# Re-splitting the per-chunk key-value state across its two PSUM banks by chunk half, with a carry between the two prefix scans

A Trainium2 kernel in raw Bass, reviewed for correctness before it was run.

## The reference

~~~python
import numpy as np
import jax
import jax.numpy as jnp
def _softmax(x, axis=-1):
    return jax.nn.softmax(x, axis=axis)
def _gelu(x):
    return jax.nn.gelu(x, approximate=True)
def _silu(x):
    return jax.nn.silu(x)
def _sigmoid(x):
    return jax.nn.sigmoid(x)
def _layernorm(x, axis=-1, eps=1e-05):
    m = jnp.mean(x, axis=axis, keepdims=True)
    v = jnp.var(x, axis=axis, keepdims=True)
    return (x - m) / jnp.sqrt(v + eps)
def _scatter_add(tgt, idx, src, axis=0):
    return tgt.at[idx].add(src)
def _segment_sum(src, seg, n):
    return jax.ops.segment_sum(src, seg, n)
kernel_name = 'mk_seq_postln_d1_jaxref_r8_a4fd52'
def setup_inputs(seed: int=0):
    np.random.seed(seed)
    _w = jnp.asarray
    def _L0_attn_setup():
        import jax, jax.numpy as jnp
        import numpy as np
        NUM_HEADS = 16
        EPS = 1e-06
        CHUNK = 128
        key = jax.random.key(seed)
        ks = jax.random.split(key, 6)
        B, T, E = (4, 256, 128)
        s = 0.02
        x = jax.random.normal(ks[0], (B, T, E), jnp.float32)
        Wq = jax.random.normal(ks[1], (E, E), jnp.float32) * s
        Wk = jax.random.normal(ks[2], (E, E), jnp.float32) * s
        Wv = jax.random.normal(ks[3], (E, E), jnp.float32) * s
        Wp = jax.random.normal(ks[4], (E, E), jnp.float32) * s
        bp = jnp.zeros((E,), jnp.float32)
        return {'x': x, 'Wq': Wq, 'Wk': Wk, 'Wv': Wv, 'Wp': Wp, 'bp': bp}
    _L0_attn_in = _L0_attn_setup()
    def _L0_ffn_setup():
        import jax, jax.numpy as jnp
        import numpy as np
        DIM = 128
        def _reference_tuple_inner(x, W_r, W_k, W_v, mu_r, mu_k):
            B, T, C = x.shape
            x_prev = jnp.concatenate([jnp.zeros((B, 1, C), x.dtype), x[:, :-1, :]], axis=1)
            xr = mu_r * x + (1.0 - mu_r) * x_prev
            xk = mu_k * x + (1.0 - mu_k) * x_prev
            r = jax.nn.sigmoid(jnp.einsum('btc,dc->btd', xr, W_r))
            k = jnp.einsum('btc,dc->btd', xk, W_k)
            k_act = jnp.square(jax.nn.relu(k))
            out = r * jnp.einsum('btc,dc->btd', k_act, W_v)
            new_state = x[:, -1, :]
            return (out, new_state)
        key = jax.random.key(seed)
        ks = jax.random.split(key, 6)
        B, T, C = (8, 256, DIM)
        x = jax.random.normal(ks[0], (B, T, C), dtype=jnp.float32)
        s = 1.0 / np.sqrt(C)
        W_r = jax.random.uniform(ks[1], (C, C), jnp.float32, -s, s)
        W_k = jax.random.uniform(ks[2], (C, C), jnp.float32, -s, s)
        W_v = jax.random.uniform(ks[3], (C, C), jnp.float32, -s, s)
        mu_r = jax.random.uniform(ks[4], (C,), jnp.float32)
        mu_k = jax.random.uniform(ks[5], (C,), jnp.float32)
        return {'x': x, 'W_r': W_r, 'W_k': W_k, 'W_v': W_v, 'mu_r': mu_r, 'mu_k': mu_k}
    _L0_ffn_in = _L0_ffn_setup()
    _d = {'L0_attn_x': _L0_attn_in['x'], 'L0_attn_Wq': _L0_attn_in['Wq'], 'L0_attn_Wk': _L0_attn_in['Wk'], 'L0_attn_Wv': _L0_attn_in['Wv'], 'L0_attn_Wp': _L0_attn_in['Wp'], 'L0_attn_bp': _L0_attn_in['bp'], 'L0_ffn_W_r': _L0_ffn_in['W_r'], 'L0_ffn_W_k': _L0_ffn_in['W_k'], 'L0_ffn_W_v': _L0_ffn_in['W_v'], 'L0_ffn_mu_r': _L0_ffn_in['mu_r'], 'L0_ffn_mu_k': _L0_ffn_in['mu_k']}
    _x0 = _d['L0_attn_x']
    _d['L0_attn_x'] = jax.random.normal(jax.random.fold_in(jax.random.key(seed), 1), (16, 512, 128), dtype=_x0.dtype)
    del _x0
    return _d
def reference(L0_attn_x, L0_attn_Wq, L0_attn_Wk, L0_attn_Wv, L0_attn_Wp, L0_attn_bp, L0_ffn_W_r, L0_ffn_W_k, L0_ffn_W_v, L0_ffn_mu_r, L0_ffn_mu_k):
    def _L0_attn_ref(x, Wq, Wk, Wv, Wp, bp):
        import jax, jax.numpy as jnp
        import numpy as np
        NUM_HEADS = 16
        EPS = 1e-06
        CHUNK = 128
        B, T, E = x.shape
        H = NUM_HEADS
        D = E // H
        N = T // CHUNK
        q = x @ Wq.T
        k = x @ Wk.T
        v = x @ Wv.T
        def split_heads(t):
            return t.reshape(B, T, H, D).transpose(0, 2, 1, 3).reshape(B, H, N, CHUNK, D)
        phi_q = jax.nn.elu(split_heads(q)) + 1.0
        phi_k = jax.nn.elu(split_heads(k)) + 1.0
        vh = split_heads(v)
        kv = jnp.einsum('bhncd,bhnce->bhnde', phi_k, vh)
        zk = phi_k.sum(axis=3)
        S_prev = jnp.concatenate([jnp.zeros_like(kv[:, :, :1]), jnp.cumsum(kv, axis=2)[:, :, :-1]], axis=2)
        Z_prev = jnp.concatenate([jnp.zeros_like(zk[:, :, :1]), jnp.cumsum(zk, axis=2)[:, :, :-1]], axis=2)
        A = jnp.einsum('bhncd,bhnsd->bhncs', phi_q, phi_k)
        mask = jnp.tril(jnp.ones((CHUNK, CHUNK), bool))
        A = jnp.where(mask, A, 0.0)
        num = jnp.einsum('bhncs,bhnse->bhnce', A, vh) + jnp.einsum('bhncd,bhnde->bhnce', phi_q, S_prev)
        den = A.sum(-1) + jnp.einsum('bhncd,bhnd->bhnc', phi_q, Z_prev) + EPS
        y = num / den[..., None]
        y = y.reshape(B, H, T, D).transpose(0, 2, 1, 3).reshape(B, T, E)
        return y @ Wp.T + bp
    def _L0_ffn_ref(x, W_r, W_k, W_v, mu_r, mu_k):
        import jax, jax.numpy as jnp
        import numpy as np
        DIM = 128
        def _reference_tuple_inner(x, W_r, W_k, W_v, mu_r, mu_k):
            B, T, C = x.shape
            x_prev = jnp.concatenate([jnp.zeros((B, 1, C), x.dtype), x[:, :-1, :]], axis=1)
            xr = mu_r * x + (1.0 - mu_r) * x_prev
            xk = mu_k * x + (1.0 - mu_k) * x_prev
            r = jax.nn.sigmoid(jnp.einsum('btc,dc->btd', xr, W_r))
            k = jnp.einsum('btc,dc->btd', xk, W_k)
            k_act = jnp.square(jax.nn.relu(k))
            out = r * jnp.einsum('btc,dc->btd', k_act, W_v)
            new_state = x[:, -1, :]
            return (out, new_state)
        return _reference_tuple_inner(x, W_r, W_k, W_v, mu_r, mu_k)[0]
    x = L0_attn_x
    x = _layernorm(x + _L0_attn_ref(x, L0_attn_Wq, L0_attn_Wk, L0_attn_Wv, L0_attn_Wp, L0_attn_bp), axis=-1)
    x = _layernorm(x + _L0_ffn_ref(x, L0_ffn_W_r, L0_ffn_W_k, L0_ffn_W_v, L0_ffn_mu_r, L0_ffn_mu_k), axis=-1)
    return x
_drawn_inputs = setup_inputs
def setup_inputs(seed=0):
    import zlib
    import numpy as np
    out = dict(_drawn_inputs(seed))
    spreads = {'L0_attn_bp': (0.0, 0.1)}
    factors = {'L0_attn_Wq': 8.0,
     'L0_attn_Wk': 8.0,
     'L0_attn_Wv': 8.0,
     'L0_attn_Wp': 8.0,
     'L0_ffn_W_r': 3.154,
     'L0_ffn_mu_r': 6.231}
    for name, (base, spread) in spreads.items():
        noise = np.random.default_rng([zlib.crc32(name.encode()), seed]).standard_normal(out[name].shape)
        drawn = base * np.exp(spread * noise) if base else spread * noise
        out[name] = jnp.asarray(drawn.astype(out[name].dtype))
    for name, factor in factors.items():
        out[name] = (out[name] * factor).astype(out[name].dtype)
    return out
~~~

## The kernel before

This version passed the check below.

~~~python
import concourse.bass as bass
from concourse import mybir
from contextlib import ExitStack
F32 = mybir.dt.float32
ALU = mybir.AluOpType
ACT = mybir.ActivationFunctionType
def postln_block_kernel(nc, x, Wq, Wk, Wv, Wp, bp, W_r, W_k, W_v, mu_r, mu_k, out):
    B, T, E = x.shape
    H, D = 16, 8
    C = 32
    G = J = 4
    TT = T // E
    NB = E // C
    NCH = T // C
    V1 = D + 1
    GV = J * V1
    HV = H * V1
    LAST = 4
    DEN_EPS, LN_EPS = 1e-6, 1e-5
    DMA = 16
    assert E == 128 and H * D == E and T == TT * E and G * J == H
    with ExitStack() as ctx:
        def sb(name, shape):
            return ctx.enter_context(nc.sbuf_tensor(name, shape, F32))
        def ps(name, shape):
            return ctx.enter_context(nc.psum_tensor(name, shape, F32))
        def sem(name):
            return ctx.enter_context(nc.semaphore(name))
        ident = sb("ident", [E, E])
        causal = sb("causal", [E, C])
        head_of_group = sb("head_of_group", [E, J])
        state_mask = sb("state_mask", [E, GV])
        restart = sb("restart", [E, GV // 2, NCH])
        minus_half = sb("minus_half", [E, 2 * TT])
        bias_row = sb("bias_row", [E, E])
        mu = sb("mu", [E, 2])
        one_minus_mu = sb("one_minus_mu", [E, 2])
        w_in = sb("w_in", [E, 7, E])
        wp_in = sb("wp_in", [E, E])
        wT = sb("wT", [E, 7, E])
        WQ, WK, WV, WP, WR, WFK, WFV = range(7)
        MU_R, MU_K = range(2)
        x_sb = sb("x_sb", [E, 2, TT, E])
        xT = sb("xT", [E, T])
        e_z = sb("e_z", [E, 2, T])
        r_z = sb("r_z", [E, 2, T])
        phiT = sb("phiT", [E, 2, 2, T])
        q_by_j = sb("q_by_j", [E, J, T])
        q_bd = sb("q_bd", [E, H, T])
        k_tok = sb("k_tok", [E, TT, E])
        v_bd = sb("v_bd", [E, 2, TT, NB, HV])
        A_sb = sb("A_sb", [E, TT, H, C])
        state = sb("state", [E, 1 + GV * NCH])
        state_own = sb("state_own", [E, NCH - 1, GV])
        state_bd = sb("state_bd", [E, G, NCH - 1, GV])
        den = sb("den", [E, 2 * C])
        rden = sb("rden", [E, 2 * C])
        y = sb("y", [E, T])
        yT = sb("yT", [E, T])
        xb = sb("xb", [E, 2, TT, E])
        z1 = sb("z1", [E, TT, E])
        x1 = sb("x1", [E, 2, TT, E])
        x1T = sb("x1T", [E, T + 1])
        mu_x = sb("mu_x", [E, 2, T])
        mixed = sb("mixed", [E, 2, T])
        th = sb("th", [E, TT, E])
        k_relu = sb("k_relu", [E, T])
        k_act = sb("k_act", [E, T])
        rk = sb("rk", [E, TT, E])
        z2 = sb("z2", [E, TT, E])
        stats = sb("stats", [E, 2 * TT, 6])
        moments = sb("moments", [E, 5, 2 * TT])
        var = sb("var", [E, 2 * TT])
        rstd = sb("rstd", [E, 2 * TT])
        shift = sb("shift", [E, 2 * TT])
        o_sb = sb("o_sb", [E, 2, TT, E])
        pA = ps("pA", [E, 2, H, C])
        pZ = ps("pZ", [E, 2, T])
        pW = ps("pW", [E, 4, T])
        def tiles(bank):
            return pW[:, bank, :].rearrange("p (t f) -> p t f", t=TT)
        pXT, pX1T, pKT, pV, pWP, pF = pW[:, 0, :], pW[:, 0, :], tiles(0), tiles(1), tiles(2), tiles(3)
        pR, pK = pZ[:, 0, :].rearrange("p (t f) -> p t f", t=TT), pZ[:, 1, :]
        pAV = pW[:, 1:3, 0:2 * HV].rearrange("p k (t b n) -> p k t b n", t=2, b=NB)
        def w_ps_view(half):
            return pA[:, half, :, :].rearrange("p h c -> p (h c)").rearrange("p (k f) -> p k f", k=4)
        KVH = GV // 2 * NCH
        pKV = pZ[:, :, 0:KVH].rearrange("p k (n t b) -> p k t b n", t=TT, b=NB)
        IDENT_DONE = 2
        HEADS_DONE = 3 + 2 * (E // C)
        CONSTS = 8 + 5 * (E // C)
        Q_POOL, Q_ACT = H // 4, 3 * H // 4
        qkv_loaded, w_loaded, wp_permuted, pool_setup = sem("qkv_loaded"), sem("w_loaded"), sem("wp_permuted"), sem("pool_setup")
        w_ps, w_ready, dve_setup = sem("w_ps"), sem("w_ready"), sem("dve_setup")
        v_bd_zeroed, q_bd_zeroed, state_bd_zeroed = sem("v_bd_zeroed"), sem("q_bd_zeroed"), sem("state_bd_zeroed")
        x_in, out_done, q_bd_in, state_bd_in = sem("x_in"), sem("out_done"), sem("q_bd_in"), sem("state_bd_in")
        xT_ps, z_ps, v_ps, kT_ps, A_ps = sem("xT_ps"), sem("z_ps"), sem("v_ps"), sem("kT_ps"), sem("A_ps")
        av_ps, kv_ps, wp_ps, x1T_ps = sem("av_ps"), sem("kv_ps"), sem("wp_ps"), sem("x1T_ps")
        r_ps, k_ps, f_ps = sem("r_ps"), sem("k_ps"), sem("f_ps")
        xT_ready, z_read, v_ready, q_by_j_ready = sem("xT_ready"), sem("z_read"), sem("v_ready"), sem("q_by_j_ready")
        k_tok_ready, x1T_ready, th_ready = sem("k_tok_ready"), sem("x1T_ready"), sem("th_ready")
        relu_ready, o_ready = sem("relu_ready"), sem("o_ready")
        phi_ready, A_masked, den_ready = sem("phi_ready"), sem("A_masked"), sem("den_ready")
        rden_ready, y_ready, yT_ready, state_ready = sem("rden_ready"), sem("y_ready"), sem("yT_ready"), sem("state_ready")
        mixed_ready, z1_ready = sem("mixed_ready"), sem("z1_ready")
        stats1_ready, stats2_ready = sem("stats1_ready"), sem("stats2_ready")
        moments_ready, var_ready, shift_ready = sem("moments_ready"), sem("var_ready"), sem("shift_ready")
        x1_ready, rk_ready = sem("x1_ready"), sem("rk_ready")
        xb_ready, state_own_ready, k_act_ready = sem("xb_ready"), sem("state_own_ready"), sem("k_act_ready")
        z2_ready, rstd_ready = sem("z2_ready"), sem("rstd_ready")
        def wait(eng, s, value):
            if not isinstance(value, int) or value > 0:
                eng.wait_ge(s, value)
        def held(eng, value):
            if not isinstance(value, int):
                eng.compute_val(value)
            return value
        FIRST_LOOPED = LAST + 1
        LOOP_END = B - 1
        DRAINED = B + 1
        assert (LOOP_END - FIRST_LOOPED) % 2 == 0
        def all_steps(eng, step, last_steps):
            for i in range(FIRST_LOOPED):
                step(i, i % 2, lambda lag, i=i: 0 <= i - lag < B)
            with eng.Fori(0, (LOOP_END - FIRST_LOOPED) // 2) as pair:
                for k in range(2):
                    step(pair * 2 + (FIRST_LOOPED + k), (FIRST_LOOPED + k) % 2, lambda lag: True)
            for i in range(LOOP_END, DRAINED):
                step(i, i % 2, lambda lag, i=i: 0 <= i - lag < B)
            last_steps()
        FIRST, SECOND, BOTH = slice(0, TT), slice(TT, 2 * TT), slice(0, 2 * TT)
        LAST_ROUNDS = {(B - 2, 1): B - 2, (B - 3, 2): B - 1, (B - 1, 1): B, (B - 2, 2): B + 1, (B - 1, 2): B + 2}
        def round_of(n, norm):
            return LAST_ROUNDS.get((n, norm), n + norm - 1) if isinstance(n, int) else n + (norm - 1)
        block = ctx.enter_context(nc.Block())
        @block.sync
        def _(sp):
            weights = tuple(enumerate((Wq, Wk, Wv, Wp, W_r, W_k, W_v)))
            sp.dma_start(x_sb[:, 0, :, :], x[0, :, :].rearrange("(t p) f -> p t f", p=E)).then_inc(x_in, DMA)
            for k, w in weights[:3]:
                sp.dma_start(w_in[:, k, :], w[:, :]).then_inc(qkv_loaded, DMA)
            for k, w in weights[3:]:
                sp.dma_start(w_in[:, k, :], w[:, :]).then_inc(w_loaded, DMA)
            sp.dma_start(bias_row[:, :], bp.rearrange("(a f) -> a f", a=1).broadcast_to([E, E])).then_inc(w_loaded, DMA)
            sp.dma_start(mu[:, 0:1], mu_r.rearrange("(f a) -> f a", a=1)).then_inc(w_loaded, DMA)
            sp.dma_start(mu[:, 1:2], mu_k.rearrange("(f a) -> f a", a=1)).then_inc(w_loaded, DMA)
            def store(n, par):
                row, done, stored = held(sp, n), held(sp, n + 1), held(sp, DMA * n)
                held(sp, n * (T * E) * 4)
                wait(sp, out_done, stored)
                sp.wait_ge(o_ready, done)
                sp.dma_start(out[row, :, :].rearrange("(t p) f -> p t f", p=E),
                             o_sb[:, par, :, :]).then_inc(out_done, DMA)
            def step(i, par, live):
                if live(1):
                    n, own = held(sp, i - 1), held(sp, i)
                    if not live(2):
                        sp.wait_ge(state_bd_zeroed, 1)
                    wait(sp, av_ps, n)
                    sp.wait_ge(state_own_ready, own)
                    for g in range(G):
                        sp.dma_start(state_bd[C * g:C * g + C, g, :, :],
                                     state_own[C * g:C * g + C, :, :]).then_inc(state_bd_in, DMA)
                if live(4):
                    store(i - 4, par)
                if live(-1):
                    n, used = held(sp, i + 1), held(sp, i)
                    held(sp, (i + 1) * (T * E) * 4)
                    wait(sp, xb_ready, used)
                    wait(sp, xT_ps, n)
                    sp.dma_start(x_sb[:, (par + 1) % 2, :, :],
                                 x[n, :, :].rearrange("(t p) f -> p t f", p=E)).then_inc(x_in, DMA)
                if live(0):
                    used, ready = held(sp, TT * i), held(sp, i + 1)
                    if not live(1):
                        sp.wait_ge(q_bd_zeroed, 3)
                    wait(sp, A_ps, used)
                    sp.wait_ge(q_by_j_ready, ready)
                    for g in range(G):
                        sp.dma_start(q_bd[C * g:C * g + C, J * g:J * g + J, :],
                                     q_by_j[C * g:C * g + C, :, :]).then_inc(q_bd_in, DMA)
            def last_steps():
                for n in range(B - 3, B):
                    store(n, n % 2)
            all_steps(sp, step, last_steps)
            sp.wait_ge(out_done, DMA * B)
        @block.gpsimd
        def _(pool):
            done = [0]
            def alone(ins):
                done[0] += 1
                ins.then_inc(pool_setup, 1)
                pool.wait_ge(pool_setup, done[0])
            def select(t, rows, compare, fill, base, pattern, step):
                alone(nc.gpsimd.affine_select(out=t[rows, :], in_=t[rows, :], compare_op=compare, fill=fill,
                                              base=base, pattern=pattern, channel_multiplier=step))
            quadrants = [slice(C * q, C * q + C) for q in range(E // C)]
            alone(nc.gpsimd.memset(ident[:, :], 0.0))
            select(ident, slice(0, E), ALU.not_equal, 1.0, 0, [[-1, E]], 1)
            alone(nc.gpsimd.memset(head_of_group[:, :], 1.0))
            for rows in quadrants:
                select(head_of_group, rows, ALU.is_ge, 0.0, 0, [[-D, J]], 1)
                select(head_of_group, rows, ALU.is_ge, 0.0, D - 1, [[D, J]], -1)
            assert done[0] == HEADS_DONE
            nc.gpsimd.memset(q_bd[:, 0:Q_POOL, :], 0.0).then_inc(q_bd_zeroed, 1)
            alone(nc.gpsimd.memset(state_mask[:, :], 1.0))
            for rows in quadrants:
                select(state_mask, rows, ALU.is_ge, 0.0, 0, [[-D, J], [0, V1]], 1)
                select(state_mask, rows, ALU.is_ge, 0.0, D - 1, [[D, J], [0, V1]], -1)
            alone(nc.gpsimd.memset(causal[:, :], 1.0))
            for rows in quadrants:
                select(causal, rows, ALU.is_ge, 0.0, 0, [[1, C]], -1)
            alone(nc.gpsimd.memset(minus_half[:, :], -0.5))
            alone(nc.gpsimd.memset(restart[:, :, :], 1.0))
            alone(nc.gpsimd.memset(restart[:, :, 0:1], 0.0))
            assert done[0] == CONSTS
            def second_residual(n, p):
                pool.wait_ge(rk_ready, n + 1)
                wait(pool, o_ready, n)
                nc.gpsimd.tensor_tensor(z2[:, :, :], rk[:, :, :], x1[:, p, :, :], ALU.add).then_inc(z2_ready, 1)
            def inverse_deviation(m, cols, first_used, second_used):
                pool.wait_ge(var_ready, m + 1)
                wait(pool, x1_ready, first_used)
                wait(pool, o_ready, second_used)
                nc.gpsimd.tensor_tensor(rstd[:, cols], var[:, cols], minus_half[:, cols],
                                        ALU.pow).then_inc(rstd_ready, 1)
            def step(i, par, live):
                if live(4):
                    second_residual(i - 4, par)
                if live(3):
                    inverse_deviation(i - 3, BOTH if live(4) else FIRST, i - 3, i - 4)
                if live(1):
                    n = i - 1
                    if not live(2):
                        pool.wait_ge(w_loaded, 7 * DMA)
                    pool.wait_ge(state_ready, 2 * (n + 1))
                    wait(pool, state_bd_in, G * DMA * n)
                    nc.gpsimd.tensor_tensor(state_own[:, :, :],
                                            state[:, 0:GV * NCH].rearrange("p (n c) -> p c n", c=NCH)[:, 1:NCH, :],
                                            state_mask[:, :].unsqueeze(1).broadcast_to([E, NCH - 1, GV]),
                                            ALU.mult).then_inc(state_own_ready, 1)
                if live(1):
                    n, p = i - 1, (par - 1) % 2
                    pool.wait_ge(xT_ps, n + 1)
                    wait(pool, z1_ready, n - 1)
                    nc.gpsimd.tensor_tensor(xb[:, p, :, :], x_sb[:, p, :, :],
                                            bias_row[:, :].unsqueeze(1).broadcast_to([E, TT, E]),
                                            ALU.add).then_inc(xb_ready, 1)
                if live(3):
                    n = i - 3
                    pool.wait_ge(relu_ready, n + 1)
                    wait(pool, f_ps, n)
                    nc.gpsimd.tensor_tensor(k_act[:, :], k_relu[:, :], k_relu[:, :], ALU.mult).then_inc(k_act_ready, 1)
            def last_steps():
                second_residual(B - 3, (B - 3) % 2)
                inverse_deviation(round_of(B - 2, 1), FIRST, B - 2, 0)
                inverse_deviation(round_of(B - 3, 2), SECOND, 0, B - 3)
                inverse_deviation(round_of(B - 1, 1), FIRST, B - 1, 0)
                inverse_deviation(round_of(B - 2, 2), SECOND, 0, B - 2)
                inverse_deviation(round_of(B - 1, 2), SECOND, 0, B - 1)
            all_steps(pool, step, last_steps)
        @block.scalar
        def _(act):
            act.wait_ge(pool_setup, IDENT_DONE)
            nc.scalar.activation(q_bd[:, Q_POOL:Q_ACT, :], ident[:, 0:1].unsqueeze(2).broadcast_to([E, Q_ACT - Q_POOL, T]),
                                 ACT.Copy, scale=0.0).then_inc(q_bd_zeroed, 1)
            def second_norm(n, par):
                act.wait_ge(shift_ready, round_of(n, 2) + 1)
                wait(act, out_done, DMA * (n - 1))
                for t in range(TT):
                    last = nc.scalar.activation(o_sb[:, par, t, :], z2[:, t, :], ACT.Identity,
                                                bias=shift[:, TT + t:TT + t + 1], scale=rstd[:, TT + t:TT + t + 1])
                last.then_inc(o_ready, 1)
            def mix_input_k(n):
                act.wait_ge(x1T_ps, n + 1)
                wait(act, mixed_ready, 2 * n)
                nc.scalar.activation(x1T[:, 1:T + 1], pX1T, ACT.Copy)
                nc.scalar.activation(mu_x[:, MU_K, :], pX1T, ACT.Copy, scale=mu[:, MU_K:MU_K + 1]).then_inc(x1T_ready, 1)
            def mix_input_r():
                nc.scalar.activation(mu_x[:, MU_R, :], pX1T, ACT.Copy, scale=mu[:, MU_R:MU_R + 1]).then_inc(x1T_ready, 1)
            def gates(n):
                act.wait_ge(k_ps, n + 1)
                wait(act, k_act_ready, n)
                nc.scalar.activation(k_relu[:, :], pK, ACT.Relu).then_inc(relu_ready, 1)
                act.wait_ge(r_ps, n + 1)
                wait(act, rk_ready, n)
                nc.scalar.activation(th[:, :, :], pR, ACT.Tanh, scale=0.5).then_inc(th_ready, 1)
            def step(i, par, live):
                if live(0):
                    n = i
                    act.wait_ge(xT_ps, n + 1)
                    wait(act, v_ps, n)
                    nc.scalar.activation(xT[:, :], pXT, ACT.Copy).then_inc(xT_ready, 1)
                if not live(1) and live(0):
                    act.wait_ge(w_ps, 1)
                    nc.scalar.activation(wT[:, 0:3, :], w_ps_view(0)[:, 0:3, :], ACT.Copy).then_inc(w_ready, 1)
                if live(4):
                    second_norm(i - 4, par)
                if live(0):
                    n = i
                    act.wait_ge(z_ps, n + 1)
                    wait(act, phi_ready, n)
                    nc.scalar.activation(e_z[:, :, :], pZ[:, :, :], ACT.Exp)
                if live(3):
                    mix_input_k(i - 3)
                if live(0):
                    nc.scalar.activation(r_z[:, :, :], pZ[:, :, :], ACT.Relu).then_inc(z_read, 1)
                if live(3):
                    mix_input_r()
                if live(0):
                    n = i
                    if not live(1):
                        act.wait_ge(v_bd_zeroed, 1)
                    act.wait_ge(v_ps, n + 1)
                    wait(act, av_ps, n - 1)
                    for b in range(NB):
                        rows = slice(C * b, C * b + C)
                        last = nc.scalar.activation(
                            v_bd[rows, par, :, b, :].rearrange("p t (h e) -> p t h e", e=V1)[:, :, :, 0:D],
                            pV[rows, :, :].rearrange("p t (h e) -> p t h e", e=D), ACT.Copy)
                    last.then_inc(v_ready, 1)
                if live(3):
                    gates(i - 3)
                if live(0):
                    n = i
                    act.wait_ge(kT_ps, n + 1)
                    wait(act, kv_ps, n)
                    nc.scalar.activation(k_tok[:, :, :], pKT, ACT.Copy).then_inc(k_tok_ready, 1)
                if live(0):
                    n = i
                    if not live(1):
                        act.wait_ge(pool_setup, HEADS_DONE)
                    act.wait_ge(phi_ready, n + 1)
                    wait(act, q_bd_in, G * DMA * n)
                    for j in range(J):
                        last = nc.scalar.activation(q_by_j[:, j, :], phiT[:, par, 0, :], ACT.Copy,
                                                    scale=head_of_group[:, j:j + 1])
                    last.then_inc(q_by_j_ready, 1)
                if not live(1) and live(0):
                    act.wait_ge(w_ps, 2)
                    nc.scalar.activation(wT[:, 3:6, :], w_ps_view(1)[:, 0:3, :], ACT.Copy)
                    nc.scalar.activation(wT[:, 6, :], w_ps_view(1)[:, 3, :], ACT.Copy, scale=0.5).then_inc(w_ready, 1)
                    act.wait_ge(w_loaded, 7 * DMA)
            def last_steps():
                mix_input_k(B - 2)
                mix_input_r()
                gates(B - 2)
                second_norm(B - 3, (B - 3) % 2)
                mix_input_k(B - 1)
                mix_input_r()
                gates(B - 1)
                second_norm(B - 2, (B - 2) % 2)
                second_norm(B - 1, (B - 1) % 2)
            all_steps(act, step, last_steps)
        @block.vector
        def _(dve):
            nc.vector.memset(v_bd[:, :, :, :, :], 0.0).then_inc(dve_setup, 1)
            nc.vector.memset(x1T[:, 0:1], 0.0)
            dve.wait_ge(dve_setup, 1)
            for b in range(NB):
                for r in range(2):
                    last = nc.vector.memset(v_bd[C * b:C * b + C, r, :, b, :].rearrange(
                        "p t (h e) -> p t h e", e=V1)[:, :, :, D:V1], 1.0)
            last.then_inc(v_bd_zeroed, 1)
            nc.vector.memset(q_bd[:, Q_ACT:H, :], 0.0).then_inc(q_bd_zeroed, 1)
            dve.wait_ge(w_loaded, 7 * DMA)
            nc.vector.tensor_copy(wp_in[:, :].rearrange("p (j g e) -> p j g e", j=J, g=G),
                                  w_in[:, WP, :].rearrange("p (g j e) -> p j g e", g=G, j=J)).then_inc(wp_permuted, 1)
            nc.vector.tensor_scalar(one_minus_mu[:, :], mu[:, :], -1.0, 1.0, ALU.mult, ALU.add).then_inc(dve_setup, 1)
            def stats_of_first(n):
                dve.wait_ge(z1_ready, n + 1)
                for t in range(TT):
                    nc.vector.bn_stats(stats[:, t, :], z1[:, t, :]).then_inc(stats1_ready, 1)
            def stats_of_second(n):
                dve.wait_ge(z2_ready, n + 1)
                for t in range(TT):
                    nc.vector.bn_stats(stats[:, TT + t, :], z2[:, t, :]).then_inc(stats2_ready, 1)
            def variances(m, cols, stats_ready, stats_value):
                twice_mean, diff, cv, diff2, within = (moments[:, k, cols] for k in range(5))
                dve.wait_ge(stats_ready, stats_value)
                nc.vector.tensor_tensor(diff, stats[:, cols, 1], stats[:, cols, 4],
                                        ALU.subtract).then_inc(moments_ready, 1)
                nc.vector.tensor_tensor(cv, stats[:, cols, 2], stats[:, cols, 5],
                                        ALU.add).then_inc(moments_ready, 1)
                nc.vector.tensor_tensor(twice_mean, stats[:, cols, 1], stats[:, cols, 4],
                                        ALU.add).then_inc(moments_ready, 1)
                dve.wait_ge(moments_ready, 5 * m + 3)
                nc.vector.scalar_tensor_tensor(diff2, diff, 0.25, diff, ALU.mult, ALU.mult).then_inc(moments_ready, 1)
                nc.vector.tensor_scalar(within, cv, 1.0 / E, LN_EPS, ALU.mult, ALU.add).then_inc(moments_ready, 1)
                dve.wait_ge(moments_ready, 5 * (m + 1))
                nc.vector.tensor_tensor(var[:, cols], diff2, within, ALU.add).then_inc(var_ready, 1)
            def shifts(m, cols):
                dve.wait_ge(rstd_ready, m + 1)
                nc.vector.scalar_tensor_tensor(shift[:, cols], moments[:, 0, cols], -0.5, rstd[:, cols],
                                               ALU.mult, ALU.mult).then_inc(shift_ready, 1)
            def first_norm(n, p):
                dve.wait_ge(shift_ready, n + 1 if not isinstance(n, int) else round_of(n, 1) + 1)
                wait(dve, z2_ready, n - 1)
                for t in range(TT):
                    last = nc.vector.tensor_scalar(x1[:, p, t, :], z1[:, t, :], rstd[:, t:t + 1],
                                                   shift[:, t:t + 1], ALU.mult, ALU.add)
                last.then_inc(x1_ready, 1)
            def normalize_attention(n):
                dve.wait_ge(av_ps, n + 1)
                flat = pAV.rearrange("p k t b (g e) -> p k (t b g) e", e=V1)
                halves = lambda a: a[:, :].rearrange("p (k c) -> p k c", k=2)
                nc.vector.tensor_scalar(halves(den), flat[:, :, :, D], DEN_EPS, None, ALU.add).then_inc(den_ready, 1)
                dve.wait_ge(den_ready, n + 1)
                nc.vector.reciprocal(rden[:, :], den[:, :]).then_inc(rden_ready, 1)
                dve.wait_ge(rden_ready, n + 1)
                nc.vector.tensor_tensor(y[:, :].rearrange("p (k a e) -> p k a e", k=2, e=D), flat[:, :, :, 0:D],
                                        halves(rden).unsqueeze(3).broadcast_to([E, 2, C, D]),
                                        ALU.mult).then_inc(y_ready, 1)
                dve.wait_ge(y_ready, n + 1)
                wait(dve, wp_ps, n)
                nc.vector.transpose(yT[:, :], y[:, :]).then_inc(yT_ready, 1)
            def mix(n, m):
                wait(dve, k_ps if m == MU_K else r_ps, n)
                dve.wait_ge(x1T_ready, 2 * n + (1 if m == MU_K else 2))
                nc.vector.scalar_tensor_tensor(mixed[:, m, :], x1T[:, 0:T], one_minus_mu[:, m:m + 1],
                                               mu_x[:, m, :], ALU.mult, ALU.add).then_inc(mixed_ready, 1)
            def mask_scores(n, t):
                dve.wait_ge(A_ps, TT * n + t + 1)
                if t == 0:
                    wait(dve, av_ps, n)
                nc.vector.tensor_tensor(A_sb[:, t, :, :], pA[:, t % 2, :, :],
                                        causal[:, :].unsqueeze(1).broadcast_to([E, H, C]),
                                        ALU.mult).then_inc(A_masked, 1)
            def first_residual(n, p):
                dve.wait_ge(wp_ps, n + 1)
                dve.wait_ge(xb_ready, n + 1)
                nc.vector.tensor_tensor(z1[:, :, :], pWP, xb[:, p, :, :], ALU.add).then_inc(z1_ready, 1)
            def gated(n):
                dve.wait_ge(th_ready, n + 1)
                dve.wait_ge(f_ps, n + 1)
                wait(dve, z2_ready, n)
                nc.vector.scalar_tensor_tensor(rk[:, :, :], th[:, :, :], 1.0, pF, ALU.add,
                                               ALU.mult).then_inc(rk_ready, 1)
            def step(i, par, live):
                if live(4):
                    stats_of_second(i - 4)
                    variances(i - 3, BOTH, stats2_ready, TT * (i - 3))
                elif live(3):
                    variances(i - 3, FIRST, stats1_ready, TT * (i - 2))
                if live(1):
                    n = i - 1
                    if not live(2):
                        dve.wait_ge(pool_setup, CONSTS)
                        dve.wait_ge(dve_setup, 2)
                    dve.wait_ge(kv_ps, n + 1)
                    wait(dve, state_own_ready, n)
                    for k in range(2):
                        nc.vector.tensor_tensor_scan(state[:, 1 + KVH * k:1 + KVH * (k + 1)],
                                                     restart[:, :, :].rearrange("p n c -> p (n c)"),
                                                     pZ[:, k, 0:KVH], 0.0, ALU.mult, ALU.add).then_inc(state_ready, 1)
                if live(3):
                    shifts(i - 3, BOTH if live(4) else FIRST)
                    first_norm(i - 3, (par - 3) % 2)
                if live(2):
                    normalize_attention(i - 2)
                if live(1):
                    mask_scores(i - 1, 0)
                if live(3):
                    mix(i - 3, MU_K)
                if live(1):
                    mask_scores(i - 1, 1)
                if live(3):
                    mix(i - 3, MU_R)
                if live(0):
                    n = i
                    dve.wait_ge(z_read, n + 1)
                    wait(dve, av_ps, n - 1)
                    nc.vector.scalar_tensor_tensor(phiT[:, par, :, :], e_z[:, :, :], 1.0, r_z[:, :, :],
                                                   ALU.min, ALU.add).then_inc(phi_ready, 1)
                if not live(1) and live(0):
                    nc.vector.memset(state_bd[:, :, :, :], 0.0).then_inc(state_bd_zeroed, 1)
                if live(1):
                    mask_scores(i - 1, 2)
                    mask_scores(i - 1, 3)
                if live(2):
                    first_residual(i - 2, par)
                if live(3):
                    gated(i - 3)
                if live(2):
                    stats_of_first(i - 2)
            def last_steps():
                def square(n):
                    dve.wait_ge(relu_ready, n + 1)
                    dve.wait_ge(f_ps, n)
                    nc.vector.tensor_tensor(k_act[:, :], k_relu[:, :], k_relu[:, :], ALU.mult).then_inc(k_act_ready, 1)
                def second_residual(n):
                    dve.wait_ge(rk_ready, n + 1)
                    dve.wait_ge(o_ready, n)
                    nc.vector.tensor_tensor(z2[:, :, :], rk[:, :, :], x1[:, n % 2, :, :], ALU.add).then_inc(z2_ready, 1)
                def variances_of_first(n):
                    variances(round_of(n, 1), FIRST, stats1_ready, TT * (n + 1))
                def variances_of_second(n):
                    stats_of_second(n)
                    variances(round_of(n, 2), SECOND, stats2_ready, TT * (n + 1))
                variances_of_first(B - 2)
                variances_of_second(B - 3)
                shifts(round_of(B - 2, 1), FIRST)
                first_norm(B - 2, (B - 2) % 2)
                normalize_attention(B - 1)
                mix(B - 2, MU_K)
                mix(B - 2, MU_R)
                first_residual(B - 1, (B - 1) % 2)
                stats_of_first(B - 1)
                variances_of_first(B - 1)
                square(B - 2)
                shifts(round_of(B - 3, 2), SECOND)
                shifts(round_of(B - 1, 1), FIRST)
                first_norm(B - 1, (B - 1) % 2)
                gated(B - 2)
                second_residual(B - 2)
                mix(B - 1, MU_K)
                mix(B - 1, MU_R)
                variances_of_second(B - 2)
                square(B - 1)
                shifts(round_of(B - 2, 2), SECOND)
                gated(B - 1)
                second_residual(B - 1)
                variances_of_second(B - 1)
                shifts(round_of(B - 1, 2), SECOND)
            all_steps(dve, step, last_steps)
        @block.tensor
        def _(pe):
            mm = nc.tensor.matmul
            def transpose_weights(half, ws):
                for k, w in enumerate(ws):
                    src = wp_in[:, :] if w == WP else w_in[:, w, :]
                    last = nc.tensor.transpose(w_ps_view(half)[:, k, :], src, ident[:, :])
                last.then_inc(w_ps, 1)
            def scores(n, p, t):
                if t == 0:
                    pe.wait_ge(q_bd_in, G * DMA * (n + 1))
                wait(pe, A_masked, TT * n + t - 1)
                for b in range(NB):
                    tok = E * t + C * b
                    last = mm(pA[C * b:C * b + C, t % 2, :, :], phiT[:, p, 1, tok:tok + C],
                              q_bd[:, :, tok:tok + C], start=True, stop=True)
                last.then_inc(A_ps, 1)
            def attend(n, p):
                pe.wait_ge(A_masked, TT * (n + 1))
                wait(pe, z1_ready, n)
                for t in range(TT):
                    for g in range(G):
                        for j in range(J):
                            h = J * g + j
                            mm(pAV[C * j:C * j + C, t // 2, t % 2, :, V1 * g:V1 * g + V1], A_sb[:, t, h, :],
                               v_bd[:, p, t, :, V1 * h:V1 * h + V1], start=(t % 2 == 0 and g == 0), stop=False,
                               skip_group_check=True)
                pe.wait_ge(state_bd_in, G * DMA * (n + 1))
                for ch in range(1, NCH):
                    t, b = ch // NB, ch % NB
                    for j in range(J):
                        last = mm(pAV[C * j:C * j + C, t // 2, t % 2, b, :], phiT[:, p, 0, C * ch:C * ch + C],
                                  state_bd[:, :, ch - 1, V1 * j:V1 * j + V1], start=False,
                                  stop=(t % 2 == 1 and b == NB - 1), skip_group_check=True)
                last.then_inc(av_ps, 1)
            def transpose_x1(n, p):
                pe.wait_ge(x1_ready, n + 1)
                for t in range(TT):
                    last = nc.tensor.transpose(pX1T[:, E * t:E * t + E], x1[:, p, t, :], ident[:, :])
                last.then_inc(x1T_ps, 1)
            def mix_product_k(n):
                pe.wait_ge(mixed_ready, 2 * n + 1)
                mm(pK, wT[:, WFK, :], mixed[:, MU_K, :], start=True, stop=True).then_inc(k_ps, 1)
            def mix_product_r(n):
                pe.wait_ge(mixed_ready, 2 * n + 2)
                for t in range(TT):
                    last = mm(pR[:, t, :], mixed[:, MU_R, E * t:E * t + E], wT[:, WR, :], start=True, stop=True)
                last.then_inc(r_ps, 1)
            def project_attention(n):
                pe.wait_ge(yT_ready, n + 1)
                for t in range(TT):
                    last = mm(pWP[:, t, :], yT[:, E * t:E * t + E], wT[:, WP, :], start=True, stop=True)
                last.then_inc(wp_ps, 1)
            def channel_mix_output(n):
                pe.wait_ge(k_act_ready, n + 1)
                wait(pe, rk_ready, n)
                for t in range(TT):
                    last = mm(pF[:, t, :], k_act[:, E * t:E * t + E], wT[:, WFV, :], start=True, stop=True)
                last.then_inc(f_ps, 1)
            def step(i, par, live):
                if live(0):
                    n = i
                    if not live(1):
                        pe.wait_ge(pool_setup, IDENT_DONE)
                    pe.wait_ge(x_in, DMA * (n + 1))
                    wait(pe, k_tok_ready, n)
                    for t in range(TT):
                        last = nc.tensor.transpose(pXT[:, E * t:E * t + E], x_sb[:, par, t, :], ident[:, :])
                    last.then_inc(xT_ps, 1)
                if not live(1) and live(0):
                    pe.wait_ge(qkv_loaded, 3 * DMA)
                    transpose_weights(0, (WQ, WK, WV))
                    pe.wait_ge(w_ready, 1)
                if live(1):
                    n, p = i - 1, (par - 1) % 2
                    pe.wait_ge(v_ready, n + 1)
                    pe.wait_ge(k_tok_ready, n + 1)
                    for t in range(TT):
                        for g in range(G):
                            for k in range(2):
                                c0 = GV * g + GV // 2 * k
                                last = mm(pKV[C * g:C * g + C, k, t, :, :], k_tok[:, t, C * g:C * g + C],
                                          v_bd[:, p, t, :, c0:c0 + GV // 2], start=True, stop=True)
                    last.then_inc(kv_ps, 1)
                if live(2):
                    if live(1):
                        pe.wait_ge(v_ready, i)
                    attend(i - 2, par)
                if live(0):
                    n = i
                    pe.wait_ge(xT_ready, n + 1)
                    wait(pe, state_ready, 2 * n)
                    mm(pZ[:, 0, :], wT[:, WQ, :], xT[:, :], start=True, stop=True)
                    mm(pZ[:, 1, :], wT[:, WK, :], xT[:, :], start=True, stop=True).then_inc(z_ps, 1)
                if live(3):
                    if live(0):
                        pe.wait_ge(xT_ready, i + 1)
                    else:
                        pe.wait_ge(k_tok_ready, B)
                    transpose_x1(i - 3, (par - 3) % 2)
                if live(1):
                    scores(i - 1, (par - 1) % 2, 0)
                    scores(i - 1, (par - 1) % 2, 1)
                if live(0):
                    n = i
                    wait(pe, y_ready, n - 1)
                    for t in range(TT):
                        last = mm(pV[:, t, :], xT[:, E * t:E * t + E], wT[:, WV, :], start=True, stop=True)
                    last.then_inc(v_ps, 1)
                if not live(1) and live(0):
                    pe.wait_ge(w_loaded, 7 * DMA)
                    pe.wait_ge(wp_permuted, 1)
                    transpose_weights(1, (WP, WR, WFK, WFV))
                if live(3):
                    if live(0):
                        pe.wait_ge(z_read, i + 1)
                    else:
                        pe.wait_ge(state_ready, 2 * i)
                    mix_product_k(i - 3)
                if not live(2) and live(1):
                    pe.wait_ge(w_ready, 2)
                if live(1):
                    scores(i - 1, (par - 1) % 2, 2)
                if live(3):
                    mix_product_r(i - 3)
                if live(0):
                    n = i
                    pe.wait_ge(phi_ready, n + 1)
                    if live(3):
                        pe.wait_ge(x1T_ready, 2 * (n - 2))
                    for t in range(TT):
                        last = nc.tensor.transpose(pKT[:, t, :], phiT[:, par, 1, E * t:E * t + E], ident[:, :])
                    last.then_inc(kT_ps, 1)
                if live(1):
                    scores(i - 1, (par - 1) % 2, 3)
                if live(2):
                    project_attention(i - 2)
                if live(3):
                    channel_mix_output(i - 3)
            def last_steps():
                attend(B - 1, (B - 1) % 2)
                pe.wait_ge(x1T_ready, 2 * (B - 2))
                transpose_x1(B - 2, (B - 2) % 2)
                project_attention(B - 1)
                pe.wait_ge(relu_ready, B - 2)
                pe.wait_ge(th_ready, B - 2)
                mix_product_k(B - 2)
                mix_product_r(B - 2)
                channel_mix_output(B - 2)
                pe.wait_ge(x1T_ready, 2 * (B - 1))
                transpose_x1(B - 1, (B - 1) % 2)
                pe.wait_ge(relu_ready, B - 1)
                pe.wait_ge(th_ready, B - 1)
                mix_product_k(B - 1)
                mix_product_r(B - 1)
                channel_mix_output(B - 1)
            all_steps(pe, step, last_steps)
_INS = ["L0_attn_x", "L0_attn_Wq", "L0_attn_Wk", "L0_attn_Wv", "L0_attn_Wp", "L0_attn_bp",
        "L0_ffn_W_r", "L0_ffn_W_k", "L0_ffn_W_v", "L0_ffn_mu_r", "L0_ffn_mu_k"]
def kernel(**inputs):
    import numpy as _np
    import concourse.bacc as _bacc
    from concourse import mybir as _mybir
    from concourse.bass_utils import run_bass_kernel_spmd as _run
    nc = _bacc.Bacc("TRN2", target_bir_lowering=False, num_devices=1)
    arrays, args = {}, []
    for name in _INS:
        a = _np.ascontiguousarray(inputs[name])
        arrays[f"in_{name}"] = a
        args.append(nc.dram_tensor(f"in_{name}", a.shape, _mybir.dt.from_np(a.dtype), kind="ExternalInput").ap())
    shape = arrays["in_L0_attn_x"].shape
    args.append(nc.dram_tensor("out_0", shape, _mybir.dt.float32, kind="ExternalOutput").ap())
    postln_block_kernel(nc, *args)
    r = _run(nc, [arrays], core_ids=[0])
    return r.results[0]["out_0"]
~~~

## The change

The chunk key-value products were split over two PSUM banks by value column, which took two matmuls per token tile and head group. This version gives each bank eight of the sixteen chunks with all 36 columns, so one 144-column matmul per tile and group is enough. The vector engine scans the first half, adds its last prefix into chunk 8 in PSUM, and then scans the second half. `state` now holds inclusive prefixes, `state_own` holds all sixteen, and the DMA to `state_bd` sends the first fifteen.

~~~diff
--- before.py
+++ after.py
@@ -29,9 +29,9 @@
         ident = sb("ident", [E, E])
         causal = sb("causal", [E, C])
         head_of_group = sb("head_of_group", [E, J])
         state_mask = sb("state_mask", [E, GV])
-        restart = sb("restart", [E, GV // 2, NCH])
+        restart = sb("restart", [E, GV, NCH // 2])
         minus_half = sb("minus_half", [E, 2 * TT])
         bias_row = sb("bias_row", [E, E])
         mu = sb("mu", [E, 2])
         one_minus_mu = sb("one_minus_mu", [E, 2])
@@ -49,10 +49,10 @@
         q_bd = sb("q_bd", [E, H, T])
         k_tok = sb("k_tok", [E, TT, E])
         v_bd = sb("v_bd", [E, 2, TT, NB, HV])
         A_sb = sb("A_sb", [E, TT, H, C])
-        state = sb("state", [E, 1 + GV * NCH])
-        state_own = sb("state_own", [E, NCH - 1, GV])
+        state = sb("state", [E, 2, GV, NCH // 2])
+        state_own = sb("state_own", [E, NCH, GV])
         state_bd = sb("state_bd", [E, G, NCH - 1, GV])
         den = sb("den", [E, 2 * C])
         rden = sb("rden", [E, 2 * C])
         y = sb("y", [E, T])
@@ -83,10 +83,10 @@
         pR, pK = pZ[:, 0, :].rearrange("p (t f) -> p t f", t=TT), pZ[:, 1, :]
         pAV = pW[:, 1:3, 0:2 * HV].rearrange("p k (t b n) -> p k t b n", t=2, b=NB)
         def w_ps_view(half):
             return pA[:, half, :, :].rearrange("p h c -> p (h c)").rearrange("p (k f) -> p k f", k=4)
-        KVH = GV // 2 * NCH
-        pKV = pZ[:, :, 0:KVH].rearrange("p k (n t b) -> p k t b n", t=TT, b=NB)
+        KVH = GV * NCH // 2
+        pKV = pZ[:, :, 0:KVH].rearrange("p k (n t b) -> p k t b n", t=TT // 2, b=NB)
         IDENT_DONE = 2
         HEADS_DONE = 3 + 2 * (E // C)
         CONSTS = 8 + 5 * (E // C)
         Q_POOL, Q_ACT = H // 4, 3 * H // 4
@@ -159,9 +159,9 @@
                     wait(sp, av_ps, n)
                     sp.wait_ge(state_own_ready, own)
                     for g in range(G):
                         sp.dma_start(state_bd[C * g:C * g + C, g, :, :],
-                                     state_own[C * g:C * g + C, :, :]).then_inc(state_bd_in, DMA)
+                                     state_own[C * g:C * g + C, 0:NCH - 1, :]).then_inc(state_bd_in, DMA)
                 if live(4):
                     store(i - 4, par)
                 if live(-1):
                     n, used = held(sp, i + 1), held(sp, i)
@@ -232,13 +232,13 @@
                 if live(1):
                     n = i - 1
                     if not live(2):
                         pool.wait_ge(w_loaded, 7 * DMA)
-                    pool.wait_ge(state_ready, 2 * (n + 1))
+                    pool.wait_ge(state_ready, 3 * (n + 1))
                     wait(pool, state_bd_in, G * DMA * n)
-                    nc.gpsimd.tensor_tensor(state_own[:, :, :],
-                                            state[:, 0:GV * NCH].rearrange("p (n c) -> p c n", c=NCH)[:, 1:NCH, :],
-                                            state_mask[:, :].unsqueeze(1).broadcast_to([E, NCH - 1, GV]),
+                    nc.gpsimd.tensor_tensor(state_own[:, :, :].rearrange("p (k c) n -> p k c n", k=2),
+                                            state[:, :, :, :].rearrange("p k n c -> p k c n"),
+                                            state_mask[:, :].unsqueeze(1).unsqueeze(1).broadcast_to([E, 2, NCH // 2, GV]),
                                             ALU.mult).then_inc(state_own_ready, 1)
                 if live(1):
                     n, p = i - 1, (par - 1) % 2
                     pool.wait_ge(xT_ps, n + 1)
@@ -449,9 +449,15 @@
                         dve.wait_ge(dve_setup, 2)
                     dve.wait_ge(kv_ps, n + 1)
                     wait(dve, state_own_ready, n)
                     for k in range(2):
-                        nc.vector.tensor_tensor_scan(state[:, 1 + KVH * k:1 + KVH * (k + 1)],
+                        if k == 1:
+                            total = state[:, 0, :, NCH // 2 - 1]
+                            chunk_8 = pKV[:, 1, 0, 0, :]
+                            dve.wait_ge(state_ready, 3 * n + 1)
+                            nc.vector.tensor_tensor(chunk_8, chunk_8, total, ALU.add).then_inc(state_ready, 1)
+                            dve.wait_ge(state_ready, 3 * n + 2)
+                        nc.vector.tensor_tensor_scan(state[:, k, :, :].rearrange("p n c -> p (n c)"),
                                                      restart[:, :, :].rearrange("p n c -> p (n c)"),
                                                      pZ[:, k, 0:KVH], 0.0, ALU.mult, ALU.add).then_inc(state_ready, 1)
                 if live(3):
                     shifts(i - 3, BOTH if live(4) else FIRST)
@@ -601,21 +607,19 @@
                     pe.wait_ge(v_ready, n + 1)
                     pe.wait_ge(k_tok_ready, n + 1)
                     for t in range(TT):
                         for g in range(G):
-                            for k in range(2):
-                                c0 = GV * g + GV // 2 * k
-                                last = mm(pKV[C * g:C * g + C, k, t, :, :], k_tok[:, t, C * g:C * g + C],
-                                          v_bd[:, p, t, :, c0:c0 + GV // 2], start=True, stop=True)
+                            last = mm(pKV[C * g:C * g + C, t // 2, t % 2, :, :], k_tok[:, t, C * g:C * g + C],
+                                      v_bd[:, p, t, :, GV * g:GV * g + GV], start=True, stop=True)
                     last.then_inc(kv_ps, 1)
                 if live(2):
                     if live(1):
                         pe.wait_ge(v_ready, i)
                     attend(i - 2, par)
                 if live(0):
                     n = i
                     pe.wait_ge(xT_ready, n + 1)
-                    wait(pe, state_ready, 2 * n)
+                    wait(pe, state_ready, 3 * n)
                     mm(pZ[:, 0, :], wT[:, WQ, :], xT[:, :], start=True, stop=True)
                     mm(pZ[:, 1, :], wT[:, WK, :], xT[:, :], start=True, stop=True).then_inc(z_ps, 1)
                 if live(3):
                     if live(0):
@@ -639,9 +643,9 @@
                 if live(3):
                     if live(0):
                         pe.wait_ge(z_read, i + 1)
                     else:
-                        pe.wait_ge(state_ready, 2 * i)
+                        pe.wait_ge(state_ready, 3 * i)
                     mix_product_k(i - 3)
                 if not live(2) and live(1):
                     pe.wait_ge(w_ready, 2)
                 if live(1):
~~~

## The check

The check is the build for the chip, then a run in the instruction-level simulator with its race detector on. The run must end, and the outputs must be finite and agree with the reference within bounds. The ways it can end:

A. it passes
B. a data race: two accesses to the same memory (SBUF, PSUM or DRAM) that nothing orders, a PSUM bank conflict among them
C. a semaphore race: a wait that different increments can meet, or an increment or clear that is not ordered with a wait and can change what the wait sees
D. deadlock or hang: instructions wait on each other for ever, whether the build finds the cycle, the simulator stops, or the run times out
E. NaN or inf turns up in an output or on the way
F. wrong values: finite, but they differ from the reference by more than the check allows
G. a read of memory that was never written or still holds another tile's data, or an access out of bounds
H. the build refuses the kernel: no space, an operand or instruction that the hardware rules do not allow, or a check of the builder such as low-precision accumulation
I. the chip stops the program with an error

## The review, before the run

Sizes: E=128, T=512, B=16, TT=4, NB=4, NCH=16, GV=36, `KVH` = 36·16//2 = 288 (unchanged).

**Layout.** `pKV` now splits 288 as n=36, t=2, b=4, so an element sits at 8n + 4(t%2) + b in bank t//2. Chunk number 4t+b equals 8·bank + c with c = 4(t%2)+b. `state[:, k, n, c]` has the same order. The Pool rearranges `"p (k c) n -> p k c n"` and `"p k n c -> p k c n"` place chunk 8k+c in `state_own` row 8k+c. `attend` reads `state_bd[..., ch - 1, ...]`, which is the inclusive prefix through ch−1, as the old shifted read gave. Row 15 is never sent, because of `0:NCH - 1`. Columns `GV * g : GV * g + GV` match `state_mask`.

**Scan and carry.** `restart` is [36, 8] with zero at c=0, so each column restarts. Chunk 8 gets S7 added before the second scan, whose first step is 0·prev + (x8+S7). That is the same sum in the same order as before.

**Least trusted place: the in-place PSUM add on `chunk_8`.**
- It follows `dve.wait_ge(kv_ps, n + 1)`, so the KV matmuls are complete.
- Its read of `total` follows `dve.wait_ge(state_ready, 3 * n + 1)`, which only the first scan's increment can satisfy.
- The second scan follows `3 * n + 2`, so the add's PSUM write has landed.
- One input is PSUM and one is SBUF, and the output is fp32, all of which the Trainium skill's PSUM page allows the Vector engine.
- That page also says Vector writes leave the written bits alone. The next matmuls into this bank (`pZ[:, 1, :]`) use `start=True`, so the modified value cannot be accumulated onto.

**Bank 1 against other engines.**
- PE's z matmuls wait `state_ready` ≥ 3n, so they follow the add and both scans of the previous batch.
- ACT's reads for Exp and Relu follow `z_ps`.
- ACT's earlier `pK` read in `gates` precedes `k_tok_ready`, on which the KV matmuls wait. The DVE write is ordered after those through `kv_ps`.
- In the drain step i=16, `mix_product_k` waits 3·16 = 48, exactly the total number of increments (3 for each of 16 batches).

**Semaphore counts.** `state_ready` is raised only by DVE, three times per batch. All waits were rescaled: Pool 3(n+1), PE 3n and 3i, DVE 3n+1 and 3n+2. DVE cannot run a batch ahead, since it needs the next `kv_ps` and `state_own_ready` ≥ n. The added waits depend only on earlier DVE instructions, so no cycle appears.

**Reuse.** `state` is overwritten only after `wait(dve, state_own_ready, n)`. `state_own` is overwritten only after `wait(pool, state_bd_in, G * DMA * n)`. Both halves of `state` are fully written before Pool reads all 576 values, so there is no unwritten read.

**Matmuls.** Each output is 32 partitions by 4×36 = 144 columns in one bank. Every group is a single `start=True, stop=True` matmul over disjoint columns. A later start in the bank clears bits, not data, and the old code relied on that too.

**Operands.**
- The Pool multiply has at most three free dimensions. `normalize_attention` already uses three, with strides 512, 9, 1.
- `unsqueeze(1).unsqueeze(1)` followed by `broadcast_to` gives matching [128, 2, 8, 36] shapes.
- Integer indexing as in `state[:, 0, :, NCH // 2 - 1]` has precedents in the file.
- SBUF grows by 35 floats per partition on roughly 155 KB, which fits.
- Loop expressions such as `3 * n + 1` have the form of the existing `5 * m + 3`.

**Residual doubt.** This is the kernel's first Vector write into PSUM, and the Pool operation has gained a free dimension. A builder objection to either is conceivable but not supported by anything on the pages.

Chances: A 93%, B 2%, C 1%, D 0.5%, E 0.5%, F 1%, G 0.5%, H 1.5%, I 0%.
Forecast: A

## The result

The version passed the check.

## Which parts matter

Each of these was run through the same check:

- the change without its part at lines 236 to 453 (from `pool.wait_ge(state_ready, 2 * (n + 1))`) of the kernel before: was refused by the build ("IndexError: slice (Some(0), Some(576), None) for dimension 1 is out of range [0, 2] for [128, 2, 36, 8] /   line 187, in postln_block_kernel: @block.gpsimd /   line 261, in _: all_steps(pool, step, last_steps)")
- the change without its part at lines 605 to 608 (from `for k in range(2):`) of the kernel before: was refused by the build ("AssertionError: matmul output free dimension mismatch: expected 72 (rhs free dimension), but got 144 /   line 532, in postln_block_kernel: @block.tensor /   line 688, in _: all_steps(pe, step, last_steps)")
- the change without its part at lines 617 to 643 (from `wait(pe, state_ready, 2 * n)`) of the kernel before: failed with a data race ("PsumBankConflict: PSUM bank conflict (core 0): PE WRITE(pZ) and the earlier DVE READ(pZ) both use PSUM bank 3, partitions 0-31, and nothing orders them: the earlier instruction is DVE instruction #18 and engine PE is only synchronized with DVE instructions through #17. Two engines may not access one 2048-byte PSUM bank within the same 32-partition quadrant at the same time, reads included and whether or not their bytes overlap (here partitions 0-127 on DVE and 0-127 on PE): the bank is one single-ported RAM per partition and the hardware does not arbitra")

## Why

The version holds because the new layout, the carry and every count on `state_ready` moved together.

**PE overwriting the KV banks.** DVE now raises `state_ready` three times per batch: first scan, carry add, second scan. The z matmuls refill both banks of `pZ` behind `wait(pe, state_ready, 3 * n)`.

The run that kept 2·n and 2·i decides this place. At step i=1, PE would wait for 2, which the first scan and the add of batch 0 already supply. The second scan may then still be reading `pZ[:, 1, :]`.

The message names DVE instruction #18, with PE synchronized through #17. Leaving out waits, DVE issues:
- two memsets, eight ones memsets and the `q_bd` memset (11);
- the `wp_in` copy and `one_minus_mu` (13);
- step 0's `phiT` operation and `state_bd` memset (15);
- step 1's first scan (16), add (17) and second scan (18).

So the unprotected read is the second scan of batch 0. Bank 3 fits the second bank of `pZ`, if `pA` takes the first two banks.

**The drain step.** That run restored both old PE waits and reports only the first conflict, so it does not test 3·16 = 48 by itself. By reading, the drain write is also covered by `pe.wait_ge(mixed_ready, 2 * n + 1)`. For n=13 that increment comes from `mix(13, MU_K)`, which DVE issues in step 16 after both scans of batch 15. Changing the drain wait alone was not run.

**The carry.** `chunk_8` is `pKV[:, 1, 0, 0, :]`, element 8n of bank 1, which is tile 2, block 0. `total` is the inclusive prefix of chunk 7. `dve.wait_ge(state_ready, 3 * n + 1)` puts the first scan before the add. `3 * n + 2` puts the add before the second scan. Since `restart` is zero at c=0, each column of the second scan starts from x8+S7. Dropping either wait would leave a same-engine read after write without a semaphore, which the Trainium skill's VectorE page says the pipeline drain does not protect. Not run.

**Pool's read.** `pool.wait_ge(state_ready, 3 * (n + 1))` covers both halves. The old 2·(n+1) would release Pool for batch 0 after the add, with the second half of `state` still to be written. Not run alone: the run that restored this whole part was refused at the old slice, `slice (Some(0), Some(576), None)`. It shows that `state` and its readers must change shape together, and nothing about the waits.

**Matmul shape.** One group now has 36·4 = 144 columns on both sides. With the old loop the build reported `expected 72 (rhs free dimension), but got 144`. A wrong element order with matching sizes would pass that comparison. The order is right because bank t//2, position 8n + 4(t%2) + b is the order that `state` and the Pool rearranges use.

**Accumulation.** The add changes PSUM data in place. The next writers of those banks use `start=True`, so the changed value is overwritten.

The evidence does not settle whether each new wait is needed by itself.

## On a chip

No chip run is shown. By the Trainium skill's PSUM page, a collision on a bank and quadrant is not arbitrated: the run can end with error 1004 or with wrong data, so the PE waits matter there too. The code's 4-byte Vector write to PSUM is a form that page allows, but the speed of the strided accesses is left open by this check.

## The review in hindsight

The forecast was right. The deciding step was to treat every `state_ready` wait as one set: "`state_ready` is raised only by DVE, three times per batch. All waits were rescaled". The review tied the z matmuls to the add and both scans of the previous batch. The run with the old PE waits shows that this order is needed: without it, nothing orders PE's write and the second scan's read of one bank.

The review put least trust in the in-place add and closed it with the two DVE waits. No run tests those: the one that restored these lines, with others, was refused by the build, so that part stands on reading. It leaned on `3·16 = 48` for the drain step and did not mention that the `mixed_ready` wait also orders that write. This is an omission, not an error.

The residual doubt about a builder objection to the Vector write into PSUM, or to the Pool operation's extra dimension, came to nothing.

## What to carry to other kernels

When an instruction that raises a counting semaphore is added to a loop, rescale every wait on that semaphore on every engine, and test the first trip with real numbers. Here a PE wait left at two of three increments left the next matmul unordered with the last read of the bank. When a buffer's shape changes, the build may catch mismatched sizes and slices, as it did here, but reading must confirm that every producer and consumer agrees on element order.
